# A change to a kernel

A Trainium2 kernel in raw Bass. Each change is traced through the code before it is run; then its result is given, and at the end why.

## The inputs

From the reference program:

~~~python
kernel_name = 'mk_gnn_preln_d4_gnn_r32_425d8b'
~~~

The reference program's inputs, by name, type and shape:

~~~text
x: float32 [50000, 64]
src: int32 [50000]
dst: int32 [50000]
edge_attr_8: float32 [50000, 8]
L1_gnn_pp_W: float32 [64, 64]
L1_gnn_pp_b: float32 [64]
L1_gnn_pi_W1: float32 [128, 64]
L1_gnn_pi_b1: float32 [64]
L1_gnn_pi_W2: float32 [64, 512]
L1_gnn_ii_W: float32 [64, 64]
L1_gnn_ii_b: float32 [64]
L2_gnn_W0: float32 [64, 64]
L2_gnn_eps0: float32 []
L2_gnn_W1: float32 [64, 64]
L2_gnn_eps1: float32 []
L2_gnn_Wm: float32 [64, 64]
L3_gnn_W1: float32 [128, 64]
L3_gnn_b1: float32 [64]
L3_gnn_W2: float32 [128, 64]
L3_gnn_b2: float32 [64]
~~~

## The kernel

This version passes the check below. Parts that the changes do not touch are left out, as marked.

~~~python
import concourse.bass as bass
from concourse import mybir
from contextlib import ExitStack
P = 128
NODES = 50000
EDGES = 50000
D = 64
COLS = 392
NPAD = P * COLS
BCOLS = 4
BLOCKS = COLS // BCOLS
BW = BCOLS * P
ETILES = 392
EPAD = P * ETILES
TILES = ETILES + BLOCKS
SLOTS = P * TILES
BASIS = 8
FS = 3 + BASIS
# ... lines 19 to 25 stand in the diff
G4 = 4
# ... lines 27 to 33 stand in the diff
    f16, bf16 = mybir.dt.float16, mybir.dt.bfloat16
    ALU, ACT, AX = mybir.AluOpType, mybir.ActivationFunctionType, mybir.AxisListType
    ds = bass.ds
# ... lines 37 to 45 stand in the diff
        def sb(name, shape, dt=f32):
            return ctx.enter_context(nc.sbuf_tensor(name, shape, dt))
# ... lines 48 to 54 stand in the diff
        w_sb = sb("w_sb", [P, len(W_NAMES) * P])
        small64 = sb("small64", [D, D + 512])
        vmix = sb("vmix", [D, BASIS * D])
        vecs = sb("vecs", [P, 4 * D + 4])
        key_s, key_d = sb("key_s", [P, TILES]), sb("key_d", [P, TILES])
        idx_s, idx_d = sb("idx_s", [P, TILES], i32), sb("idx_d", [P, TILES], i32)
        own_s = sb("own_s", [P, TILES], i32)
        basis = sb("basis", [P, TILES, BASIS])
# ... lines 63 to 69 stand in the diff
        lower16, ones16 = mats16[:, 0:P], mats16[:, P:2 * P]
        W = {n: w_sb[:, i * P:(i + 1) * P] for i, n in enumerate(W_NAMES)}
        b_pi1, b_ii, b_s1, b_s2 = (vecs[:, i * D:(i + 1) * D] for i in range(4))
        b_pp, ep0, ep1 = (vecs[:, 4 * D + i:4 * D + i + 1] for i in range(3))
        phase_end = sem("phase_end")
        const_in, edges_in, filled = sem("const_in"), sem("edges_in"), sem("filled")
        dve_step = sem("dve_step")
        deg_oh, deg_mm = sem("deg_oh"), sem("deg_mm")
        pe_prep, dve_prep, act_prep = sem("pe_prep"), sem("dve_prep"), sem("act_prep")
        rk_oh = [sem(f"rk_oh{s}") for s in range(2)]
        rk_mm = [sem(f"rk_mm{s}") for s in range(2)]
        rk_row = [sem(f"rk_row{s}") for s in range(2)]
        rk_pay = [sem(f"rk_pay{s}") for s in range(2)]
        rk_cum = [sem(f"rk_cum{s}") for s in range(2)]
        rk_dve = sem("rk_dve")
        sent = [[sem(f"sent{s}{u}") for u in range(G4)] for s in range(2)]
        issuing = sem("issuing")
        tab_in = sem("tab_in")
        staged = sem("staged")
        got = [sem(f"got{h}") for h in range(2)]
        got_tile = [sem(f"got_tile{u}") for u in range(U)]
        got_tile2 = [sem(f"got_tile2_{u}") for u in range(U)]
        part_hi, part_r1, part_mid, part_r2, parts_ready = (
            sem(n) for n in ("part_hi", "part_r1", "part_mid", "part_r2", "parts_ready"))
        msg_hi, msg_r1, msg_mid, msg_r2 = (sem(n) for n in ("msg_hi", "msg_r1", "msg_mid", "msg_r2"))
# ... lines 95 to 109 stand in the diff
            phase_no[name] = phase_no.get(name, 0) + 1
            e.drain().then_inc(phase_end, 1)
            e.wait_ge(phase_end, 5 * phase_no[name])
        def wait_past(e, s, v):
            if isinstance(v, int) and v <= 0:
                return
            e.wait_ge(s, v)
        o = 0
        def scratch(n):
            nonlocal o
            o += n
            return acc[:, o - n:o]
# ... lines 122 to 132 left out
        wo = 0
# ... lines 134 to 168 left out
        def prep_vector(e):
            steps = [0]
            def step(ins):
                steps[0] += 1
                ins.then_inc(dve_step, 1)
                e.wait_ge(dve_step, steps[0])
# ... lines 175 to 231 left out
            for s in range(2):
                ins = v.tensor_scalar(cmp16[0:BLOCKS, s * TILES:(s + 1) * TILES], iota16[0:BLOCKS, 0:TILES],
# ... lines 234 to 236 left out
            for s in range(2):
                ins = v.tensor_scalar(block_at[0:1, s, :].rearrange("p (k u) -> p k u", u=8)[:, :, 0:HU],
# ... lines 239 to 252 left out
            def link(ins, before):
                n[0] += 1
                ins.then_inc(rk_dve, 1)
                e.wait_ge(rk_dve, before + n[0])
# ... lines 257 to 304 left out
        def prep_tensor(e):
            mm = nc.tensor.matmul
# ... lines 307 to 319 left out
            for s in range(2):
                ins = mm(PS[0:BLOCKS, 1024 + s:1025 + s], degb[:, s * BLOCKS:(s + 1) * BLOCKS], ones32,
                         start=True, stop=True)
            ins.then_inc(pe_prep, 1)
            e.wait_ge(dve_prep, 3)
            for s in range(2):
                mm(PS[0:BLOCKS, 1536 + s:1537 + s], pre_inc, tl[0:BLOCKS, s:s + 1], start=True, stop=True)
                ins = mm(PS[:, 2048 + s * BLOCKS:2048 + (s + 1) * BLOCKS], tl_w[0:BLOCKS, s * P:(s + 1) * P],
                         pre_exc, start=True, stop=True)
            ins.then_inc(pe_prep, 1)
            e.wait_ge(dve_prep, 4)
            for s in range(2):
                ins = mm(PS[:, 2560 + 512 * s:2560 + 512 * s + TILES], ones16[0:BLOCKS, :],
                         cmp16[0:BLOCKS, s * TILES:(s + 1) * TILES], start=True, stop=True)
            ins.then_inc(pe_prep, 1)
            for b in range(BASIS):
                ins = mm(PS[0:D, 3584 + b * D:3584 + (b + 1) * D], small64[:, D + b * D:D + (b + 1) * D],
                         small64[:, 0:D], start=True, stop=True)
            ins.then_inc(pe_prep, 1)
# ... lines 339 to 357 left out
        def prep_gpsimd(e):
            e.wait_ge(filled, 32)
            def group(g):
                for s in range(2):
                    e.wait_ge(rk_row[s], g + 1)
                    e.wait_ge(rk_pay[s], g + 1)
                    e.sem_inc(issuing, 1)
# ... lines 365 to 378 left out
        wp = 0
        def ring(n, dt=f32):
# ... lines 381 to 383 left out
            a = work[:, wp - words:wp]
            return a if dt == f32 else a.bitcast(dt)
        HALVES = TILES // HU
        LOOPS = TILES // U
        LAG = 7
        stage = [ring(HU + 1, i32) for _ in range(2)]
        stage2 = [ring(HU + 1, i32) for _ in range(2)]
        rows = [ring(HU * D) for _ in range(2)]
        rows2 = [ring(HU * D) for _ in range(2)]
        parts = [ring(HU * 3 * D, bf16) for _ in range(2)]
        onehot = [ring(BW, bf16) for _ in range(2)]
        iota_w = iota16[:, 0:BW]
        h_r = [ring(D) for _ in range(2)]
        ht_r = [ring(P) for _ in range(2)]
# ... lines 398 to 404 stand in the diff
                self.t0, self.h0 = k * TILES, k * HALVES
                self.g0 = plain * LOOPS * 16 * HU
                self.s0 = plain * HALVES
        def sums(par):
            return PS[:, 512 * par:512 * par + BCOLS * D]
        def tile_sum(e, q, t, par, part3):
            e.wait_ge(onehot_ready, q.t0 + t + 1)
            wait_past(e, added, q.t0 + t - 1)
            for j in range(BCOLS):
                for k in range(3):
                    ins = nc.tensor.matmul(sums(par)[:, j * D:(j + 1) * D], onehot[par][:, j * P:(j + 1) * P],
                                           part3[:, k * D:(k + 1) * D], start=(k == 0), stop=(k == 2))
            ins.then_inc(sum_ready, 1)
# ... lines 418 to 421 left out
        def add_tile(e, q, t, par, where):
# ... lines 423 to 425 left out
            nc.vector.tensor_tensor(a, a, sums(par), ALU.add).then_inc(added, 1)
# ... lines 427 to 429 left out
        def pass_gpsimd(e, q):
            def body(i):
                for h in range(2):
# ... lines 433 to 435 left out
                    e.sem_inc(issuing, 1)
                    for u in range(HU):
                        if q.table2 is not None:
                            wait_past(e, h_ready, (i - 1) * U + h * HU + u + 1)
                            e.sem_inc(issuing, 1)
# ... lines 441 to 450 left out
        def pass_scalar(e, q):
            def stage_half(half, h):
                e.copy(stage[h][:, 0:HU], q.idx[:, ds(half * HU, HU)]).then_inc(staged, 1)
            def split(i, h, stages):
# ... lines 455 to 457 left out
                e.wait_ge(got[h], q.g0 + 16 * HU * (i + 1))
                wait_past(e, sum_ready, q.t0 + (half - 1) * HU)
                e.copy(hi, r).then_inc(part_hi, 1)
# ... lines 461 to 463 left out
                e.copy(mid, r).then_inc(part_mid, 1)
                e.wait_ge(part_r2, q.s0 + half + 1)
                e.copy(lo, r).then_inc(parts_ready, 1)
# ... lines 467 to 485 left out
        def pass_vector(e, q, regs):
            def rest(half, h, k):
                got_part, signal = ((part_hi, part_r1), (part_mid, part_r2))[k]
                r = rows[h].rearrange("p (u d) -> p u d", d=D)
                part = parts[h].rearrange("p (u k d) -> p u k d", k=3, d=D)[:, :, k, :]
                e.wait_ge(got_part, q.s0 + half + 1)
                nc.vector.tensor_tensor(r, r, part, ALU.subtract).then_inc(signal, 1)
            def half_step(half, h, splits, last=False):
                at = load_blocks(e, q, half - 1, regs)
# ... lines 495 to 509 left out
        def edge_tensor(e, q):
            mm = nc.tensor.matmul
            def turn(t, par):
                e.wait_ge(h_ready, t + 1)
                wait_past(e, ht_ready, t - 1)
                mm(PS[0:D, 1024 + 512 * par:1024 + 512 * par + P], h_r[par], ident,
                   start=True, stop=True).then_inc(ht_mm, 1)
# ... lines 517 to 540 left out
        def edge_scalar(e, q):
# ... lines 542 to 554 left out
            def next_part(t, slot, k, ready, signal):
                e.wait_ge(ready, t + 1)
                e.copy(msg_part[slot][:, k * D:(k + 1) * D], msg_r[slot]).then_inc(signal, 1)
            def late(t, u):
                first, last = (t, t) if isinstance(t, int) else (LAG, 0)
# ... lines 560 to 581 left out
        def edge_vector(e, q, regs):
# ... lines 583 to 585 left out
            def ends(t, u, i):
# ... lines 587 to 590 left out
                v.tensor_tensor(h_r[u % 2], rows[u // HU][:, r], rows2[u // HU][:, r], ALU.add).then_inc(h_ready, 1)
            def weigh(t, par):
                e.wait_ge(z_mm, t + 1)
                v.tensor_tensor(zb_r[par][:, 0:BASIS * D].rearrange("p (b c) -> p b c", b=BASIS),
                                PS[:, 2048 + 512 * par:2560 + 512 * par].rearrange("p (b c) -> p b c", b=BASIS),
                                basis[:, ds(t, 1), :].rearrange("p o b -> p (o b)").unsqueeze(2).to_broadcast([P, BASIS, D]),
                                ALU.mult).then_inc(z_used, 1)
                e.wait_ge(z_used, t + 1)
                wait_past(e, msg_hi, t - 1)
                v.tensor_reduce(pre_r[par], zb_r[par].rearrange("p (b c) -> p c b", c=D), AX.X,
                                ALU.add).then_inc(pre_ready, 1)
            def rest(t, slot, k, ready, signal):
                e.wait_ge(ready, t + 1)
                v.tensor_tensor(msg_r[slot], msg_r[slot], msg_part[slot][:, k * D:(k + 1) * D],
                                ALU.subtract).then_inc(signal, 1)
            def late(t, u, where):
                first, last = (t, t) if isinstance(t, int) else (LAG, 0)
# ... lines 608 to 617 left out
            def half_step(i, h):
                half = 2 * i + h
                at = None if isinstance(half, int) and half == 0 else load_blocks(e, q, half - 1, regs)
                for u in range(h * HU, (h + 1) * HU):
                    ends(i * U + u, u, i)
                    late(i * U + u, u, at and at[u % HU])
            half_step(0, 0)
            half_step(0, 1)
            with e.Fori(1, LOOPS) as i:
                half_step(i, 0)
                half_step(i, 1)
            at = load_blocks(e, q, HALVES - 1, regs)
            for u in range(LAG):
                late(TILES + u, TILES + u, at[u])
        def chunk_of(a, n):
# ... lines 633 to 963 stand in the diff
        def _(e):
            prep_sync(e)
            prep_sync_end(e)
            end_phase(e, "sync")
            for k, ph in enumerate(phases):
# ... lines 969 to 972 left out
        def _(e):
            prep_gpsimd(e)
            end_phase(e, "pool")
            for k, ph in enumerate(phases):
                dense_gpsimd(e, ph)
                end_phase(e, "pool")
                for q in passes[k]:
                    pass_gpsimd(e, q)
                end_phase(e, "pool")
        @block.scalar
        def _(e):
# ... lines 984 to 990 stand in the diff
                end_phase(e, "act")
        @block.tensor
        def _(e):
# ... lines 994 to 1000 stand in the diff
                end_phase(e, "pe")
        @block.vector
        def _(e):
            regs = [e.alloc_register(f"block_at_{u}") for u in range(8)]
            prep_vector(e)
            end_phase(e, "dve")
            for k, ph in enumerate(phases):
                dense_vector(e, ph, *vector_parts[k])
# ... lines 1009 to 1012 left out
def kernel(**inputs):
# ... lines 1014 to 1039 left out
    w1, s1, s2 = a["L1_gnn_pi_W1"], a["L3_gnn_W1"], a["L3_gnn_W2"]
# ... lines 1041 to 1047 left out
    arrays = {
# ... lines 1049 to 1055 left out
    arrays = {f"in_{n}": np.ascontiguousarray(v) for n, v in arrays.items()}
    args = [nc.dram_tensor(n, v.shape, mybir.dt.from_np(v.dtype), kind="ExternalInput").ap()
            for n, v in arrays.items()]
    args.append(nc.dram_tensor("out", (NPAD, D), mybir.dt.float32, kind="ExternalOutput").ap())
# ... lines 1060 to 1062 left out
~~~

## The check

Each version is built for the chip and then run in the instruction-level simulator with its race detector on. The run must end, and the outputs must be finite and agree with the reference within bounds. A version can fail by a data race, a semaphore race, a deadlock, NaN or inf, wrong values, a read of memory that it has not written, or a refusal by the build. The simulator fills memory that was never written with NaN and refuses most reads of bytes that still belong to an earlier tile.

## Change 1, to the kernel above

~~~diff
--- before.py
+++ after.py
@@ -19,7 +19,7 @@
 FD = 2
 U = 14
 HU = U // 2
-CC = 14
+CC = 8
 CHUNKS = COLS // CC
 CE = CC * D
 PAIRS = CC // 2
@@ -27,7 +27,7 @@
 GROUPS = ETILES // G4
 EPS = 1e-5
 CONST_COLS = 128 + 2 * 98
-W_NAMES = ["pp", "w1a", "w1b", "g0", "gm", "g1", "s1x", "s1a", "s2x", "s2a"]
+W_NAMES = ["pp", "w1a", "w1b", "g0", "g1", "gm", "s1a", "s1x", "s2a", "s2x"]
 def build_program(nc, x_in, src_in, dst_in, attr_in, consts32, consts16, weights, w2t, iiw,
                   vectors, out):
     f32, i32 = mybir.dt.float32, mybir.dt.int32
@@ -37,9 +37,10 @@
     def dram(name, shape):
         return nc.dram_tensor(name, shape, f32, kind="Internal").ap()
     tab_s, tab_d = dram("tab_s", [SLOTS, FS]), dram("tab_d", [SLOTS, FD])
-    t_g0, t_g1, t_a, t_c, t_h2, t_h1, t_h3, t_h4 = (
-        dram(n, [NPAD, D]) for n in ("t_g0", "t_g1", "t_a", "t_c", "t_h2", "t_h1", "t_h3", "t_h4"))
-    r_0, r_1, r_2, r_3, r_4, r_5 = (dram(n, [NPAD, D]) for n in ("r_0", "r_1", "r_2", "r_3", "r_4", "r_5"))
+    t_g0, t_g1, t_a, t_c, t_y0, t_y1, t_s1, t_s2 = (
+        dram(n, [NPAD, D]) for n in ("t_g0", "t_g1", "t_a", "t_c", "t_y0", "t_y1", "t_s1", "t_s2"))
+    r_0, r_1, r_2, r_3, r_4, r_5, r_6, r_s1 = (
+        dram(n, [NPAD, D]) for n in ("r_0", "r_1", "r_2", "r_3", "r_4", "r_5", "r_6", "r_s1"))
     def per_partition(t):
         return t.rearrange("(p c) d -> p (c d)", p=P)
     with ExitStack() as ctx:
@@ -48,7 +49,7 @@
         def sem(name):
             return ctx.enter_context(nc.semaphore(name))
         acc = sb("acc", [P, COLS * D])
-        work = sb("work", [P, 14 * CE])
+        work = sb("work", [P, 19 * CE])
         iota16 = sb("iota16", [P, 512], f16)
         mats16 = sb("mats16", [P, 2 * P], f16)
         c32 = sb("c32", [P, CONST_COLS])
@@ -63,7 +64,7 @@
         block_at = sb("block_at", [1, 2, TILES // HU * 8], i32)
         dinv, rdeg = sb("dinv", [P, COLS]), sb("rdeg", [P, COLS])
         zero = sb("zero", [P, 1])
-        st = sb("st", [P, 16, CC])
+        st = sb("st", [P, 4, CC])
         PS = ctx.enter_context(nc.psum_tensor("PS", [P, 4096], f32))
         ident = c32[:, 0:P]
         pre_inc, pre_exc = c32[0:BLOCKS, P:P + 98], c32[0:BLOCKS, P + 98:P + 196]
@@ -95,15 +96,14 @@
         onehot_ready, sum_ready, added = sem("onehot_ready"), sem("sum_ready"), sem("added")
         h_ready, ht_mm, ht_ready, z_mm, z_used, pre_ready, msg_ready = (
             sem(n) for n in ("h_ready", "ht_mm", "ht_ready", "z_mm", "z_used", "pre_ready", "msg_ready"))
-        loaded = [sem(f"loaded{h}") for h in range(2)]
-        stored = [sem(f"stored{h}") for h in range(2)]
-        n_dve = sem("n_dve")
-        in_used, out_ready, acc_used, cleared = (sem(n) for n in ("in_used", "out_ready", "acc_used", "cleared"))
+        in1_loaded, in2_loaded, stored1, stored2 = (
+            [sem(f"{n}_{h}") for h in range(2)] for n in ("in1_loaded", "in2_loaded", "stored1", "stored2"))
+        v1_step, v1_done, v2_done, e_done = (sem(n) for n in ("v1_step", "v1_done", "v2_done", "e_done"))
+        acc_used, cleared = sem("acc_used"), sem("cleared")
         centered, squared, var_ready, root_ready = (
             sem(n) for n in ("centered", "squared", "var_ready", "root_ready"))
-        mm_in = sem("mm_in")
-        turned, turned_sb, prod, prod_act = (sem(n) for n in ("turned", "turned_sb", "prod", "prod_act"))
-        prod2, prod3, prod_out = sem("prod2"), sem("prod3"), sem("prod_out")
+        x_ready, turned, turned_sb, multiplied = (sem(n) for n in ("x_ready", "turned", "turned_sb", "multiplied"))
+        pp_done, p1_ready = sem("pp_done"), sem("p1_ready")
         block = ctx.enter_context(nc.Block())
         phase_no = {}
         def end_phase(e, name):
@@ -398,7 +398,7 @@
         zb_r = [ring((BASIS + 1) * D) for _ in range(2)]
         pre_r = [ring(D) for _ in range(2)]
         msg_r = [ring(D) for _ in range(HU)]
-        assert wp <= 14 * CE
+        assert max(wo, wp) <= 19 * CE
         class Pass:
             def __init__(self, table, idx, key, side, k, plain, table2=None):
                 self.table, self.idx, self.key, self.side, self.table2 = table, idx, key, side, table2
@@ -633,331 +633,286 @@
             return a[:, ds(n * CE, CE)]
         def buf(k):
             return work[:, k * CE:(k + 1) * CE]
+        def two(k):
+            return [buf(k), buf(k + 1)]
         def c3(a):
             return a.rearrange("p (c d) -> p c d", d=D)
         def per_node(a, n):
             return a[:, ds(n * CC, CC)].unsqueeze(2).to_broadcast([P, CC, D])
         def feat(a):
             return a.unsqueeze(1).to_broadcast([P, CC, D])
-        IN0, IN1 = [buf(0), buf(1)], [buf(2), buf(3)]
-        OUT0, OUT1, OUT2 = [buf(4), buf(5)], [buf(6), buf(7)], [buf(8), buf(9)]
-        TMP0, TMP1, TMP2, TMP3 = buf(10), buf(11), buf(12), buf(13)
-        HALF = CHUNKS // 2
+        A0, A1, B0 = two(0), two(2), two(4)
+        O1, O2, O3 = two(6), two(8), two(10)
+        XIN, XT = two(12), two(14)
+        CEN, SQ, TMP = buf(16), buf(17), buf(18)
+        P1T = two(2)
+        TURNED = PS[:, 0:CE]
+        MULT = [[PS[:, 1024 * (h + 1) + 512 * k:1024 * (h + 1) + 512 * k + CE] for k in range(2)] for h in range(2)]
+        PP = PS[:, 512:512 + CE]
+        mean, var, rstd, root = (st[:, k, :] for k in range(4))
         class Phase:
-            def __init__(self, k, ins, outs, norm, prods, uses_acc=True):
-                self.k, self.ins, self.outs, self.norm, self.prods, self.uses_acc = k, ins, outs, norm, prods, uses_acc
-                self.c0 = k * CHUNKS
-        def over_chunks(e, chunk):
-            chunk(0, 0, 0)
-            chunk(0, 1, 1)
-            with e.Fori(1, HALF) as j:
-                chunk(j, 0, 2 * j)
-                chunk(j, 1, 2 * j + 1)
-        totals = dict(ld=0, st=0, ln=0, acc=0, mi=0)
+            def __init__(self, k, in1, in2, out1, out2, norm, uses_acc):
+                self.k, self.in1, self.in2, self.out1, self.out2 = k, in1, in2, out1, out2
+                self.norm, self.uses_acc = norm, uses_acc
+                self.prods = bool(out2)
+        counted = {"chunks": 0, "norm": 0, "acc": 0, "prods": 0}
+        moved = {name: [0, 0] for name in ("in1", "in2", "out1", "out2")}
         def plan(ph):
-            ph.ld0, ph.st0, ph.ln0, ph.acc0, ph.mi0 = (totals[x] for x in ("ld", "st", "ln", "acc", "mi"))
-            totals["ld"] += 16 * len(ph.ins) * HALF
-            totals["st"] += 16 * len(ph.outs) * HALF
-            totals["ln"] += CHUNKS if ph.norm else 0
-            totals["acc"] += CHUNKS if ph.uses_acc else 0
-            totals["mi"] += CHUNKS if ph.prods else 0
+            ph.c0, ph.ln0, ph.acc0, ph.m0 = counted.values()
+            for name, times in zip(counted, (1, ph.norm, ph.uses_acc, ph.prods)):
+                counted[name] += CHUNKS * times
+            ph.l1, ph.l2, ph.s1, ph.s2 = (list(at) for at in moved.values())
+            for at, arrays in zip(moved.values(), (ph.in1, ph.in2, ph.out1, ph.out2)):
+                for h in range(2):
+                    at[h] += 16 * len(arrays) * ((CHUNKS + 1 - h) // 2)
             return ph
+        def exists(n):
+            return not isinstance(n, int) or 0 <= n < CHUNKS
+        def over_chunks(e, step):
+            for n in range(-3, 2):
+                step(n, n % 2, n // 2)
+            with e.Fori(1, CHUNKS // 2 - 1) as j:
+                step(2 * j, 0, j)
+                step(2 * j + 1, 1, j)
+            for n in range(CHUNKS // 2 * 2 - 2, CHUNKS):
+                step(n, n % 2, n // 2)
         def dense_sync(e, ph):
-            bufs_in, bufs_out = [IN0, IN1], [OUT0, OUT1, OUT2]
-            def load(n, h):
-                wait_past(e, in_used, ph.c0 + n - 1 if not (isinstance(n, int) and n < 2) else 0)
-                for a, t in zip(bufs_in, ph.ins):
-                    e.dma_start(a[h], chunk_of(per_partition(t), n)).then_inc(loaded[h], 16)
-            def store(n, h):
-                e.wait_ge(out_ready, ph.c0 + n + 1)
-                for a, t in zip(bufs_out, ph.outs):
-                    e.dma_start(chunk_of(per_partition(t), n), a[h]).then_inc(stored[h], 16)
-            load(0, 0)
-            load(1, 1)
-            store(0, 0)
-            with e.Fori(1, HALF) as j:
-                load(2 * j, 0)
-                store(2 * j - 1, 1)
-                load(2 * j + 1, 1)
-                store(2 * j, 0)
-            store(CHUNKS - 1, 1)
+            def load1(n, h, j):
+                wait_past(e, v1_done, ph.c0 + n - 1 if not (isinstance(n, int) and n < 2) else 0)
+                for a, t in zip((A0, A1), ph.in1):
+                    e.dma_start(a[h], chunk_of(per_partition(t), n)).then_inc(in1_loaded[h], 16)
+            def load2(n, h, j):
+                wait_past(e, v2_done, ph.m0 + n - 1 if not (isinstance(n, int) and n < 2) else 0)
+                for a, t in zip((B0,), ph.in2):
+                    e.dma_start(a[h], chunk_of(per_partition(t), n)).then_inc(in2_loaded[h], 16)
+            def store1(n, h):
+                e.wait_ge(v1_done, ph.c0 + n + 1)
+                for a, t in zip((O1, O2), ph.out1):
+                    e.dma_start(chunk_of(per_partition(t), n), a[h]).then_inc(stored1[h], 16)
+            def store2(n, h):
+                e.wait_ge(v2_done, ph.m0 + n + 1)
+                e.wait_ge(e_done, ph.m0 + n + 1)
+                for a, t in zip((O2, O3), ph.out2):
+                    e.dma_start(chunk_of(per_partition(t), n), a[h]).then_inc(stored2[h], 16)
+            def step(n, h, j):
+                if exists(n + 3):
+                    load1(n + 3, 1 - h, j)
+                if exists(n + 2) and ph.out1:
+                    store1(n + 2, h)
+                if exists(n + 1) and ph.in2:
+                    load2(n + 1, 1 - h, j)
+                if exists(n) and ph.out2:
+                    store2(n, h)
+            over_chunks(e, step)
             for h in range(2):
-                e.wait_ge(stored[h], ph.st0 + 16 * len(ph.outs) * HALF)
+                n = (CHUNKS + 1 - h) // 2
+                if ph.out1:
+                    e.wait_ge(stored1[h], ph.s1[h] + 16 * len(ph.out1) * n)
+                if ph.out2:
+                    e.wait_ge(stored2[h], ph.s2[h] + 16 * len(ph.out2) * n)
         def dense_gpsimd(e, ph):
-            if not ph.uses_acc:
+            if not ph.uses_acc or ph.k == LAST:
                 return
-            def chunk(j, h, n):
-                e.wait_ge(acc_used, ph.acc0 + n + 1)
-                e.tensor_copy(chunk_of(acc, n), zero[:, 0:1].to_broadcast([P, CE])).then_inc(cleared, 1)
-            over_chunks(e, chunk)
-        def dense_vector(e, ph, first_part, last_part):
+            def step(n, h, j):
+                if exists(n):
+                    e.wait_ge(acc_used, ph.acc0 + n + 1)
+                    e.tensor_copy(chunk_of(acc, n), zero[:, 0:1].to_broadcast([P, CE])).then_inc(cleared, 1)
+            over_chunks(e, step)
+        def dense_vector(e, ph, v1, v2):
             v = nc.vector
-            count = [0]
-            def chunk(j, h, n, before):
-                count[0] = 0
+            per_chunk = []
+            def run_v1(n, h):
+                count = [0]
+                before = link_base[0] + (per_chunk[0] * n if per_chunk else 0)
                 def link(ins):
                     count[0] += 1
-                    ins.then_inc(n_dve, 1)
-                    e.wait_ge(n_dve, before + count[0])
-                e.wait_ge(loaded[h], ph.ld0 + 16 * len(ph.ins) * (j + 1))
-                wait_past(e, stored[h], ph.st0 + 16 * len(ph.outs) * j)
-                first_part(e, ph, v, h, n, link)
-                last_part(e, ph, v, h, n, link)
-                return count[0]
-            base = dve_total[0]
-            k = chunk(0, 0, 0, base)
-            assert chunk(0, 1, 1, base + k) == k
-            with e.Fori(1, HALF) as j:
-                chunk(j, 0, 2 * j, base + 2 * j * k)
-                chunk(j, 1, 2 * j + 1, base + 2 * j * k + k)
-            dve_total[0] += k * CHUNKS
-        dve_total = [0]
-        mean, var, rstd = st[:, 0, :], st[:, 1, :], st[:, 2, :]
-        root = st[:, 3, :]
+                    ins.then_inc(v1_step, 1)
+                    e.wait_ge(v1_step, before + count[0])
+                v1(e, ph, v, n, h, link)
+                per_chunk.append(count[0])
+                assert len(set(per_chunk)) == 1
+            def step(n, h, j):
+                if exists(n + 2):
+                    j1 = j + 1
+                    e.wait_ge(in1_loaded[h], ph.l1[h] + 16 * len(ph.in1) * (j1 + 1))
+                    if ph.out1:
+                        wait_past(e, stored1[h], ph.s1[h] + 16 * len(ph.out1) * j1)
+                    if ph.prods:
+                        wait_past(e, turned, ph.m0 + n + 1)
+                    run_v1(n + 2, h)
+                if exists(n) and ph.prods:
+                    if ph.in2:
+                        e.wait_ge(in2_loaded[h], ph.l2[h] + 16 * len(ph.in2) * (j + 1))
+                    wait_past(e, stored2[h], ph.s2[h] + 16 * len(ph.out2) * j)
+                    e.wait_ge(multiplied, ph.m0 + n + 1)
+                    v2(e, ph, v, n, h)
+            over_chunks(e, step)
+            link_base[0] += per_chunk[0] * CHUNKS
+        link_base = [0]
         def bc(a):
             return a.unsqueeze(2).to_broadcast([P, CC, D])
-        def normalise(e, ph, v, n, link, src, dst, cen):
+        def normalise(e, ph, v, n, link, src, dst):
             link(v.tensor_reduce(mean, c3(src), AX.X, ALU.add))
             link(v.tensor_scalar(mean, mean, 1.0 / D, None, ALU.mult))
-            v.tensor_tensor(c3(cen), c3(src), bc(mean), ALU.subtract).then_inc(centered, 1)
+            v.tensor_tensor(c3(CEN), c3(src), bc(mean), ALU.subtract).then_inc(centered, 1)
             e.wait_ge(squared, ph.ln0 + n + 1)
-            link(v.tensor_reduce(var, c3(TMP1), AX.X, ALU.add))
+            link(v.tensor_reduce(var, c3(SQ), AX.X, ALU.add))
             v.tensor_scalar(var, var, 1.0 / D, EPS, ALU.mult, ALU.add).then_inc(var_ready, 1)
             e.wait_ge(root_ready, ph.ln0 + n + 1)
             link(v.reciprocal(rstd, root))
-            link(v.scalar_tensor_tensor(c3(dst), c3(cen), 0.0, bc(rstd), ALU.max, ALU.mult))
-        def norm_scalar(e, ph, n):
-            e.wait_ge(centered, ph.ln0 + n + 1)
-            e.activation(TMP1, TMP0, ACT.Square).then_inc(squared, 1)
-            e.wait_ge(var_ready, ph.ln0 + n + 1)
-            e.activation(root, var, ACT.Sqrt).then_inc(root_ready, 1)
-        def nothing(*a):
-            pass
-        def p0_last(e, ph, v, h, n, link):
-            x = IN0[h]
-            normalise(e, ph, v, n, link, x, TMP2, TMP0)
-            link(v.tensor_tensor(c3(OUT0[h]), c3(TMP2), per_node(dinv, n), ALU.mult))
-            v.scalar_tensor_tensor(OUT1[h], TMP2, 1.0 / 3.0, x, ALU.mult, ALU.add).then_inc(out_ready, 1)
-            e.wait_ge(out_ready, ph.c0 + n + 1)
-            e.sem_inc(in_used, 1)
-        def p1_last(e, ph, v, h, n, link):
-            v.tensor_tensor(c3(TMP2), c3(chunk_of(acc, n)), per_node(dinv, n), ALU.mult).then_inc(acc_used, 1)
+            return v.scalar_tensor_tensor(c3(dst), c3(CEN), 0.0, bc(rstd), ALU.max, ALU.mult)
+        def finish(e, ph, n):
+            if ph.prods:
+                e.wait_ge(x_ready, ph.m0 + n + 1)
+            e.sem_inc(v1_done, 1)
+        def p0_v1(e, ph, v, n, h, link):
+            x = A0[h]
+            link(normalise(e, ph, v, n, link, x, TMP))
+            link(v.tensor_tensor(c3(O1[h]), c3(TMP), per_node(dinv, n), ALU.mult))
+            link(v.scalar_tensor_tensor(O2[h], TMP, 1.0 / 3.0, x, ALU.mult, ALU.add))
+            finish(e, ph, n)
+        def p1_v1(e, ph, v, n, h, link):
+            v.tensor_tensor(c3(TMP), c3(chunk_of(acc, n)), per_node(dinv, n), ALU.mult).then_inc(acc_used, 1)
             e.wait_ge(acc_used, ph.acc0 + n + 1)
-            link(v.tensor_tensor(c3(OUT0[h]), c3(TMP2), per_node(dinv, n), ALU.mult))
-            v.scalar_tensor_tensor(OUT1[h], TMP2, 1.0 / 3.0, IN0[h], ALU.mult, ALU.add).then_inc(out_ready, 1)
-            e.wait_ge(out_ready, ph.c0 + n + 1)
-            e.sem_inc(in_used, 1)
-        def p2_first(e, ph, v, h, n, link):
-            v.tensor_tensor(c3(TMP2), c3(chunk_of(acc, n)), per_node(dinv, n), ALU.mult).then_inc(acc_used, 1)
+            link(v.tensor_tensor(c3(O1[h]), c3(TMP), per_node(dinv, n), ALU.mult))
+            link(v.scalar_tensor_tensor(O2[h], TMP, 1.0 / 3.0, A0[h], ALU.mult, ALU.add))
+            finish(e, ph, n)
+        def p2_v1(e, ph, v, n, h, link):
+            v.tensor_tensor(c3(TMP), c3(chunk_of(acc, n)), per_node(dinv, n), ALU.mult).then_inc(acc_used, 1)
             e.wait_ge(acc_used, ph.acc0 + n + 1)
-            link(v.scalar_tensor_tensor(TMP2, TMP2, 1.0 / 3.0, IN0[h], ALU.mult, ALU.add))
-            normalise(e, ph, v, n, link, TMP2, TMP3, TMP0)
-            e.sem_inc(mm_in, 1)
-            link(v.tensor_tensor(OUT0[h], TMP2, TMP3, ALU.add))
-            e.sem_inc(in_used, 1)
-        def p2_last(e, ph, v, h, n, link):
-            e.wait_ge(prod3, n + 1)
-            ac = PS[:, 2048:2048 + PAIRS * 256].rearrange("p (g s c) -> p g s c", s=2, c=P)
-            v.tensor_tensor(OUT1[h].rearrange("p (g n d) -> p g n d", n=2, d=D),
-                            ac[:, :, 0, :].rearrange("p g (n d) -> p g n d", d=D),
-                            b_pi1.unsqueeze(1).unsqueeze(1).to_broadcast([P, PAIRS, 2, D]), ALU.add)
-            link(v.tensor_copy(OUT2[h].rearrange("p (g c) -> p g c", c=P), ac[:, :, 1, :]))
-            e.sem_inc(prod_out, 1)
-            e.sem_inc(out_ready, 1)
-        def turn_chunk(srcs, at):
-            for k, s in enumerate(srcs):
+            link(v.scalar_tensor_tensor(TMP, TMP, 1.0 / 3.0, A0[h], ALU.mult, ALU.add))
+            normalise(e, ph, v, n, link, TMP, XIN[h]).then_inc(x_ready, 1)
+            e.wait_ge(x_ready, ph.m0 + n + 1)
+            link(v.tensor_tensor(O1[h], TMP, XIN[h], ALU.add))
+            finish(e, ph, n)
+        def p2_v2(e, ph, v, n, h):
+            v.tensor_tensor(c3(O2[h]), c3(MULT[h][0]), feat(b_pi1), ALU.add).then_inc(v2_done, 1)
+        def p3_v1(e, ph, v, n, h, link):
+            v.tensor_tensor(O1[h], chunk_of(acc, n), A0[h], ALU.add).then_inc(acc_used, 1)
+            e.wait_ge(acc_used, ph.acc0 + n + 1)
+            normalise(e, ph, v, n, link, O1[h], XIN[h]).then_inc(x_ready, 1)
+            finish(e, ph, n)
+        def p3_v2(e, ph, v, n, h):
+            v.tensor_copy(O2[h], MULT[h][0]).then_inc(v2_done, 1)
+        def p4_v1(e, ph, v, n, h, link):
+            v.scalar_tensor_tensor(TMP, A0[h], ep0, chunk_of(acc, n), ALU.mult, ALU.add).then_inc(acc_used, 1)
+            e.wait_ge(acc_used, ph.acc0 + n + 1)
+            v.tensor_scalar(XIN[h], TMP, 0.0, None, ALU.max).then_inc(x_ready, 1)
+            finish(e, ph, n)
+        def p4_v2(e, ph, v, n, h):
+            v.scalar_tensor_tensor(O3[h], MULT[h][1], 0.5, B0[h], ALU.mult, ALU.add).then_inc(v2_done, 1)
+        def p5_v1(e, ph, v, n, h, link):
+            v.scalar_tensor_tensor(TMP, A0[h], ep1, chunk_of(acc, n), ALU.mult, ALU.add).then_inc(acc_used, 1)
+            e.wait_ge(acc_used, ph.acc0 + n + 1)
+            link(v.tensor_scalar(TMP, TMP, 0.0, 0.5, ALU.max, ALU.mult))
+            link(v.tensor_tensor(O1[h], TMP, A1[h], ALU.add))
+            normalise(e, ph, v, n, link, O1[h], XIN[h]).then_inc(x_ready, 1)
+            finish(e, ph, n)
+        def p5_v2(e, ph, v, n, h):
+            v.tensor_tensor(c3(O3[h]), c3(MULT[h][1]), feat(b_s1), ALU.add).then_inc(v2_done, 1)
+        def p6_v1(e, ph, v, n, h, link):
+            v.tensor_tensor(c3(TMP), c3(chunk_of(acc, n)), per_node(rdeg, n), ALU.mult).then_inc(acc_used, 1)
+            e.wait_ge(acc_used, ph.acc0 + n + 1)
+            link(v.tensor_tensor(TMP, TMP, A0[h], ALU.add))
+            v.tensor_scalar(XIN[h], TMP, 0.0, None, ALU.max).then_inc(x_ready, 1)
+            finish(e, ph, n)
+        def p6_v2(e, ph, v, n, h):
+            v.tensor_tensor(O3[h], MULT[h][1], B0[h], ALU.add).then_inc(v2_done, 1)
+        def p7_v1(e, ph, v, n, h, link):
+            v.tensor_tensor(c3(TMP), c3(chunk_of(acc, n)), per_node(rdeg, n), ALU.mult).then_inc(acc_used, 1)
+            e.wait_ge(acc_used, ph.acc0 + n + 1)
+            link(v.tensor_tensor(TMP, TMP, A0[h], ALU.add))
+            link(v.tensor_tensor(c3(O1[h]), c3(TMP), feat(b_s2), ALU.add))
+            finish(e, ph, n)
+        def dense_tensor(e, ph, weights_of):
+            mm = nc.tensor.matmul
+            def turn(n, h):
+                e.wait_ge(x_ready, ph.m0 + n + 1)
+                wait_past(e, turned_sb, ph.m0 + n)
                 for g in range(PAIRS):
-                    ins = nc.tensor.transpose(PS[:, at + 1024 * k + g * P:at + 1024 * k + (g + 1) * P],
-                                              s[:, g * P:(g + 1) * P], ident)
-            return ins
-        def p2_tensor(e, ph):
-            mm = nc.tensor.matmul
-            def chunk(j, h, n):
-                e.wait_ge(mm_in, ph.mi0 + n + 1)
-                wait_past(e, turned_sb, n)
-                turn_chunk([TMP3], 0).then_inc(turned, 1)
-                e.wait_ge(turned_sb, n + 1)
-                wait_past(e, prod_act, n)
-                mm(PS[:, 1024:1536], W["pp"], OUTT[:, 0:512], start=True, stop=True)
-                mm(PS[:, 1536:1024 + CE], W["pp"], OUTT[:, 512:CE], start=True, stop=True).then_inc(prod, 1)
-                e.wait_ge(prod_act, n + 1)
-                wait_past(e, prod_out, n)
+                    ins = nc.tensor.transpose(TURNED[:, g * P:(g + 1) * P], XIN[h][:, g * P:(g + 1) * P], ident)
+                ins.then_inc(turned, 1)
+            def multiply(n, h, src, w):
+                wait_past(e, v2_done, ph.m0 + n - 1)
+                wait_past(e, e_done, ph.m0 + n - 1)
                 for g in range(PAIRS):
-                    ins = mm(PS[:, 2048 + g * 256:2048 + (g + 1) * 256], P1T[:, g * P:(g + 1) * P],
-                             w_sb[:, P:3 * P], start=True, stop=True)
-                ins.then_inc(prod3, 1)
-            over_chunks(e, chunk)
-        OUTT, P1T = IN1[0], IN1[1]
-        def p2_scalar(e, ph):
-            def chunk(j, h, n):
-                norm_scalar(e, ph, n)
-                e.wait_ge(turned, n + 1)
-                wait_past(e, prod, n)
-                e.copy(OUTT, PS[:, 0:CE]).then_inc(turned_sb, 1)
-                e.wait_ge(prod, n + 1)
-                wait_past(e, prod3, n)
-                e.activation(P1T, PS[:, 1024:1024 + CE], ACT.Tanh, bias=b_pp).then_inc(prod_act, 1)
-            over_chunks(e, chunk)
-        def p3_last(e, ph, v, h, n, link):
-            v.tensor_tensor(OUT1[h], chunk_of(acc, n), IN0[h], ALU.add).then_inc(acc_used, 1)
-            e.wait_ge(acc_used, ph.acc0 + n + 1)
-            e.sem_inc(in_used, 1)
-            normalise(e, ph, v, n, link, OUT1[h], OUT0[h], TMP0)
-            e.sem_inc(out_ready, 1)
-        def gin_first(ep):
-            def part(e, ph, v, h, n, link):
-                v.scalar_tensor_tensor(TMP3, IN0[h], ep, chunk_of(acc, n), ALU.mult, ALU.add).then_inc(mm_in, 1)
-                e.wait_ge(mm_in, ph.mi0 + n + 1)
-                e.sem_inc(acc_used, 1)
-            return part
-        def p4_last(e, ph, v, h, n, link):
-            e.wait_ge(prod3, CHUNKS + n + 1)
-            v.scalar_tensor_tensor(OUT1[h], PS[:, 3072:3072 + CE], 0.5, IN1[h], ALU.mult, ALU.add).then_inc(prod_out, 1)
-            e.wait_ge(prod_out, CHUNKS + n + 1)
-            e.sem_inc(in_used, 1)
-        def p4_tensor(e, ph):
-            mm = nc.tensor.matmul
-            c0 = CHUNKS
-            def chunk(j, h, n):
-                e.wait_ge(mm_in, ph.mi0 + n + 1)
-                wait_past(e, turned_sb, c0 + n)
-                turn_chunk([TMP3], 0).then_inc(turned, 1)
-                e.wait_ge(turned_sb, c0 + n + 1)
-                wait_past(e, prod_act, c0 + n)
-                mm(PS[:, 1024:1536], W["g0"], TMP0[:, 0:512], start=True, stop=True)
-                mm(PS[:, 1536:1024 + CE], W["g0"], TMP0[:, 512:CE], start=True, stop=True)
-                for g in range(PAIRS):
-                    ins = mm(PS[:, 2048 + g * P:2048 + (g + 1) * P], TMP0[:, g * P:(g + 1) * P], W["g0"],
-                             start=True, stop=True)
-                ins.then_inc(prod, 1)
-                e.wait_ge(prod_act, c0 + n + 1)
-                wait_past(e, prod_out, c0 + n)
-                for g in range(PAIRS):
-                    ins = mm(PS[:, 3072 + g * P:3072 + (g + 1) * P], TMP1[:, g * P:(g + 1) * P], W["gm"],
-                             start=True, stop=True)
-                ins.then_inc(prod3, 1)
-            over_chunks(e, chunk)
-        def p4_scalar(e, ph):
-            c0 = CHUNKS
-            def chunk(j, h, n):
-                e.wait_ge(turned, c0 + n + 1)
-                wait_past(e, prod, c0 + n)
-                e.copy(TMP0, PS[:, 0:CE]).then_inc(turned_sb, 1)
-                e.wait_ge(prod, c0 + n + 1)
-                wait_past(e, prod3, c0 + n)
-                wait_past(e, stored[h], ph.st0 + 16 * len(ph.outs) * j)
-                e.activation(TMP1, PS[:, 1024:1024 + CE], ACT.Relu)
-                e.activation(OUT0[h], PS[:, 2048:2048 + CE], ACT.Relu).then_inc(prod_act, 1)
-                e.wait_ge(prod_out, c0 + n + 1)
-                e.wait_ge(prod_act, c0 + n + 1)
-                e.sem_inc(out_ready, 1)
-            over_chunks(e, chunk)
-        def p5_last(e, ph, v, h, n, link):
-            e.wait_ge(prod_act, 2 * CHUNKS + n + 1)
-            v.tensor_tensor(OUT1[h], TMP2, IN1[h], ALU.add).then_inc(prod_out, 1)
-            e.wait_ge(prod_out, 2 * CHUNKS + n + 1)
-            e.sem_inc(in_used, 1)
-            normalise(e, ph, v, n, link, OUT1[h], OUT0[h], TMP0)
-            e.sem_inc(out_ready, 1)
-        OTH = OUT2[0]
-        def p5_tensor(e, ph):
-            mm, c0 = nc.tensor.matmul, 2 * CHUNKS
-            def chunk(j, h, n):
-                e.wait_ge(mm_in, ph.mi0 + n + 1)
-                wait_past(e, turned_sb, c0 + n)
-                turn_chunk([TMP3], 0).then_inc(turned, 1)
-                e.wait_ge(turned_sb, c0 + n + 1)
-                wait_past(e, prod_act, c0 + n)
-                for g in range(PAIRS):
-                    ins = mm(PS[:, 1024 + g * P:1024 + (g + 1) * P], OTH[:, g * P:(g + 1) * P], W["g1"],
-                             start=True, stop=True)
-                ins.then_inc(prod, 1)
-            over_chunks(e, chunk)
-        def p5_scalar(e, ph):
-            c0 = 2 * CHUNKS
-            def chunk(j, h, n):
-                e.wait_ge(turned, c0 + n + 1)
-                wait_past(e, prod, c0 + n)
-                e.copy(OTH, PS[:, 0:CE]).then_inc(turned_sb, 1)
-                e.wait_ge(prod, c0 + n + 1)
-                wait_past(e, prod_out, c0 + n)
-                e.activation(TMP2, PS[:, 1024:1024 + CE], ACT.Relu, scale=0.5).then_inc(prod_act, 1)
-                norm_scalar(e, ph, n)
-            over_chunks(e, chunk)
-        def sage_first(e, ph, v, h, n, link):
-            v.tensor_tensor(c3(TMP3), c3(chunk_of(acc, n)), per_node(rdeg, n), ALU.mult).then_inc(mm_in, 1)
-            e.wait_ge(mm_in, ph.mi0 + n + 1)
-            e.sem_inc(acc_used, 1)
-        def sage_tensor(wx, wa, c0):
-            mm = nc.tensor.matmul
-            def run(e, ph):
-                def chunk(j, h, n):
-                    e.wait_ge(mm_in, ph.mi0 + n + 1)
-                    wait_past(e, turned_sb, c0 + n)
-                    turn_chunk([IN0[h], TMP3], 0).then_inc(turned, 1)
-                    e.wait_ge(turned_sb, c0 + n + 1)
-                    wait_past(e, prod_out, c0 + n)
-                    for g in range(PAIRS):
-                        o_ = PS[:, 2048 + g * P:2048 + (g + 1) * P]
-                        mm(o_, TMP0[:, g * P:(g + 1) * P], W[wx], start=True, stop=False)
-                        ins = mm(o_, TMP1[:, g * P:(g + 1) * P], W[wa], start=False, stop=True)
-                    ins.then_inc(prod, 1)
-                over_chunks(e, chunk)
+                    for k, name in enumerate(w):
+                        ins = mm(MULT[h][k][:, g * P:(g + 1) * P], src[:, g * P:(g + 1) * P], W[name],
+                                 start=True, stop=True)
+                ins.then_inc(multiplied, 1)
+            def step(n, h, j):
+                if ph.k == 2:
+                    if exists(n):
+                        e.wait_ge(turned_sb, ph.m0 + n + 1)
+                        wait_past(e, p1_ready, n)
+                        mm(PP, W["pp"], XT[h], start=True, stop=True).then_inc(pp_done, 1)
+                    if exists(n + 1):
+                        turn(n + 1, 1 - h)
+                    if exists(n):
+                        e.wait_ge(p1_ready, n + 1)
+                        multiply(n, h, P1T[h], weights_of)
+                    return
+                if exists(n + 1):
+                    turn(n + 1, 1 - h)
+                if exists(n):
+                    e.wait_ge(turned_sb, ph.m0 + n + 1)
+                    multiply(n, h, XT[h], weights_of)
+            over_chunks(e, step)
+        def dense_scalar(e, ph, evacuate):
+            def norm_part(n):
+                e.wait_ge(centered, ph.ln0 + n + 1)
+                e.activation(SQ, CEN, ACT.Square).then_inc(squared, 1)
+                e.wait_ge(var_ready, ph.ln0 + n + 1)
+                e.activation(root, var, ACT.Sqrt).then_inc(root_ready, 1)
+            def copy_turned(n, h):
+                e.wait_ge(turned, ph.m0 + n + 1)
+                wait_past(e, pp_done if ph.k == 2 else multiplied, (0 if ph.k == 2 else ph.m0) + n - 1)
+                e.copy(XT[h], TURNED).then_inc(turned_sb, 1)
+            def step(n, h, j):
+                if exists(n + 1) and ph.prods:
+                    copy_turned(n + 1, 1 - h)
+                if ph.k == 2 and exists(n):
+                    e.wait_ge(pp_done, n + 1)
+                    wait_past(e, multiplied, ph.m0 + n - 1)
+                    e.activation(P1T[h], PP, ACT.Tanh, bias=b_pp).then_inc(p1_ready, 1)
+                if exists(n + 2) and ph.norm:
+                    norm_part(n + 2)
+                if exists(n) and ph.prods:
+                    e.wait_ge(multiplied, ph.m0 + n + 1)
+                    wait_past(e, stored2[h], ph.s2[h] + 16 * len(ph.out2) * j)
+                    evacuate(e, n, h)
+            if ph.prods or ph.norm:
+                over_chunks(e, step)
+        def evac(which, out_bufs):
+            def run(e, n, h):
+                e.copy(out_bufs[h], MULT[h][which]).then_inc(e_done, 1)
             return run
-        def sage_scalar(c0, last):
-            def run(e, ph):
-                def chunk(j, h, n):
-                    e.wait_ge(turned, c0 + n + 1)
-                    wait_past(e, prod, c0 + n)
-                    e.copy(TMP0, PS[:, 0:CE])
-                    e.copy(TMP1, PS[:, 1024:1024 + CE]).then_inc(turned_sb, 1)
-                    if not last:
-                        e.wait_ge(prod_out, c0 + n + 1)
-                        wait_past(e, stored[h], ph.st0 + 16 * len(ph.outs) * j)
-                        e.activation(OUT0[h], TMP2, ACT.Relu).then_inc(out_ready, 1)
-                over_chunks(e, chunk)
-            return run
-        def p6_last(e, ph, v, h, n, link):
-            e.wait_ge(prod, 3 * CHUNKS + n + 1)
-            wait_past(e, out_ready, ph.c0 + n)
-            v.tensor_tensor(c3(TMP2), c3(PS[:, 2048:2048 + CE]), feat(b_s1), ALU.add).then_inc(prod_out, 1)
-            e.wait_ge(prod_out, 3 * CHUNKS + n + 1)
-            e.sem_inc(in_used, 1)
-        def p7_last(e, ph, v, h, n, link):
-            link(v.tensor_tensor(c3(TMP2), c3(IN1[h]), feat(b_s2), ALU.add))
-            e.wait_ge(prod, 4 * CHUNKS + n + 1)
-            v.tensor_tensor(OUT0[h], PS[:, 2048:2048 + CE], TMP2, ALU.add).then_inc(prod_out, 1)
-            e.wait_ge(prod_out, 4 * CHUNKS + n + 1)
-            e.sem_inc(in_used, 1)
-            e.sem_inc(out_ready, 1)
-        def norm_only_scalar(e, ph):
-            over_chunks(e, lambda j, h, n: norm_scalar(e, ph, n))
+        def evac_none(e, n, h):
+            e.sem_inc(e_done, 1)
         phases = [
-            plan(Phase(0, [x_in], [t_g0, r_0], True, False, False)),
-            plan(Phase(1, [r_0], [t_g1, r_1], False, False)),
-            plan(Phase(2, [r_1], [r_2, t_a, t_c], True, True)),
-            plan(Phase(3, [r_2], [t_h2, r_3], True, False)),
-            plan(Phase(4, [t_h2, r_3], [t_h1, r_4], False, True)),
-            plan(Phase(5, [t_h1, r_4], [t_h3, r_5], True, True)),
-            plan(Phase(6, [t_h3], [t_h4], False, True)),
-            plan(Phase(7, [t_h4, r_5], [out], False, True)),
+            plan(Phase(0, [x_in], [], [t_g0, r_0], [], True, False)),
+            plan(Phase(1, [r_0], [], [t_g1, r_1], [], False, True)),
+            plan(Phase(2, [r_1], [], [r_2], [t_a, t_c], True, True)),
+            plan(Phase(3, [r_2], [], [r_3], [t_y0], True, True)),
+            plan(Phase(4, [t_y0], [r_3], [], [t_y1, r_4], False, True)),
+            plan(Phase(5, [t_y1, r_4], [], [r_5], [t_s1, r_s1], True, True)),
+            plan(Phase(6, [r_s1], [r_5], [], [t_s2, r_6], False, True)),
+            plan(Phase(7, [r_6], [], [out], [], False, True)),
         ]
-        vector_parts = [(nothing, p0_last), (nothing, p1_last), (p2_first, p2_last), (nothing, p3_last),
-                        (gin_first(ep0), p4_last), (gin_first(ep1), p5_last), (sage_first, p6_last),
-                        (sage_first, p7_last)]
-        scalar_parts = [norm_only_scalar, nothing, p2_scalar, norm_only_scalar, p4_scalar, p5_scalar,
-                        sage_scalar(3 * CHUNKS, False), sage_scalar(4 * CHUNKS, True)]
-        tensor_parts = [nothing, nothing, p2_tensor, nothing, p4_tensor, p5_tensor,
-                        sage_tensor("s1x", "s1a", 3 * CHUNKS), sage_tensor("s2x", "s2a", 4 * CHUNKS)]
+        LAST = len(phases) - 1
+        vector_parts = [(p0_v1, None), (p1_v1, None), (p2_v1, p2_v2), (p3_v1, p3_v2), (p4_v1, p4_v2),
+                        (p5_v1, p5_v2), (p6_v1, p6_v2), (p7_v1, None)]
+        evacs = [None, None, evac(1, O3), evac_none, evac(0, O2), evac(0, O2), evac(0, O2), None]
+        products = [None, None, ("w1a", "w1b"), ("g0",), ("g1", "gm"), ("s1a", "s1x"), ("s2a", "s2x"), None]
         S, DD = (idx_s, key_s, 0), (idx_d, key_d, 1)
         passes = {
             0: [Pass(t_g0, *S, 0, 0), Pass(t_g0, *DD, 1, 1)],
             1: [Pass(t_g1, *S, 2, 2), Pass(t_g1, *DD, 3, 3)],
             2: [Pass(t_c, *S, 4, 4, t_a)],
-            3: [Pass(t_h2, *DD, 5, 4)],
-            4: [Pass(t_h1, *DD, 6, 5)],
-            5: [Pass(t_h3, *S, 7, 6)],
-            6: [Pass(t_h4, *S, 8, 7)],
+            3: [Pass(t_y0, *DD, 5, 4)],
+            4: [Pass(t_y1, *DD, 6, 5)],
+            5: [Pass(t_s1, *S, 7, 6)],
+            6: [Pass(t_s2, *S, 8, 7)],
             7: [],
         }
         @block.sync
@@ -984,7 +939,7 @@
             prep_scalar(e)
             end_phase(e, "act")
             for k, ph in enumerate(phases):
-                scalar_parts[k](e, ph)
+                dense_scalar(e, ph, evacs[k])
                 end_phase(e, "act")
                 for q in passes[k]:
                     (edge_scalar if q.table2 is not None else pass_scalar)(e, q)
@@ -994,7 +949,8 @@
             prep_tensor(e)
             end_phase(e, "pe")
             for k, ph in enumerate(phases):
-                tensor_parts[k](e, ph)
+                if ph.prods:
+                    dense_tensor(e, ph, products[k])
                 end_phase(e, "pe")
                 for q in passes[k]:
                     (edge_tensor if q.table2 is not None else pass_tensor)(e, q)
~~~

### Trace

1. The diff, hunk by hunk.
 - CC 14→8, so CHUNKS = 49 (odd), CE = 512, PAIRS = 4.
 - W_NAMES is reordered.
 - Four of the DRAM temporaries are renamed, and r_6 and r_s1 are added.
 - `work` becomes 19*CE = 9728 words (was 12544). `st` shrinks to 4 rows of 8.
 - New semaphores: in1/in2_loaded, stored1/2, v1_step, v1_done, v2_done, e_done, x_ready, multiplied, pp_done, p1_ready.
 - The assert becomes `max(wo, wp) <= 19 * CE`.
 - The dense phases become a pipeline: v1 two chunks ahead, turn one ahead, then multiply, v2 and evacuation.
 - Products move before aggregation (t_y0, t_y1, t_s1, t_s2).
 - The scalar and tensor blocks call `dense_scalar` and `dense_tensor`.

2. Space. The printed rings take 16 + 16 + 896 + 896 + 1344 + 512 + 128 + 256 + 1152 + 128 + 448 = 5792 words, below 9728. `wo` comes from lines that are left out, so the assert on it cannot be evaluated here. Total SBUF falls by about 12 KiB. `buf(18)` ends at 19*512 = 9728 exactly. The semaphore list grows by only a few.

3. Loop coverage. Static n = -3..1; Fori j = 1..22 gives n = 2..45; the tail is 46, 47, 48. Inside the loop n+3 reaches 48 at most, so `exists` returning True for a register is right. At n = 46, n+3 = 49 is skipped and n+2 = 48 runs. Parity: n = -3 has h = 1, and load1(0) uses 1-h = 0. For v1, j1 = j+1 is 0 at n = -2 and at n = -1 (since -1//2 = -1). In the tail n = 46 has j = 23, j1 = 24, and chunk 48 is the 25th even chunk: the wait is l1[0]+16*len*25. `plan` adds (49+1-h)//2 = 25 and 24, which agrees.

4. Is A0[h] overwritten early? load1(n) waits v1_done >= c0+n-1, which is chunk n-2 finished. v1_done is a bare `sem_inc`, which the sequencer may fire before datapath work completes. In p3, `finish` first waits x_ready for the last op and acc_used covers the add; in p0, p1 and p7 every op is linked or waited on; in p2 the last add is linked. Each sem_inc follows completed work.

5. DMA semaphores. Can two chunks' transfers fill one count? load1(n+2) waits v1_done of n, and v1(n) waited for the full count. store1(n+2) needs v1(n+2), which waited stored1 of n. stored2 is waited on by both v2 and evacuation before store2(n+2). load2(n+1) waits v2_done >= m0+n, chunk n-1. One batch per semaphore is in flight, and only full counts are used. At the end sync waits both stored sets to their totals.

6. Normalise scratch. CEN of n+1 is written after `squared` of n. SQ is rewritten only after a linked reduce. `var` is rewritten after root_ready, and root is rewritten after a linked reciprocal. `mean` is read by the centered op, whose completion is implied by `squared`. No stale same-engine read remains.

7. XIN, TURNED, XT. v1(n+2) writes XIN[h] after turned >= m0+n+1 (chunk n). turn(n) waits turned_sb >= m0+n (chunk n-1 copied out of bank 0). copy_turned(n) waits multiplied (pp_done in phase 2) >= base+n-1, chunk n-2, which last read XT[h]. p2's O1 add and the transposes both only read XIN. These counts all hold.

8. PSUM banks. TURNED is bank 0 and PP is bank 1; MULT h=0 is banks 2 and 3, h=1 is banks 4 and 5. The Trainium skill's PSUM page says any two engines on one bank and quadrant at once collide, even reading. Phase 2: v2 reads MULT[h][0], ACT reads [1]. Phases 4 to 6: ACT reads [0], v2 reads [1]. Phase 3: evac_none. multiply(n) waits v2_done and e_done >= m0+n-1, both readers of n-2. PP(n) waits p1_ready >= n. No pair shares a bank unordered, and each 512-wide fp32 output fills one bank.

9. Output buffers. Phase 2: O1 by v1, O2 by v2, O3 by ACT. Phases 4 to 6: O2 by ACT, O3 by v2, O1 by v1 in phase 5. store2 waits v2_done and e_done. P1T is A1, and phase 2 has one in1, so nothing loads there. tanh(n) waits multiplied >= m0+n-1 before reusing it.

10. Deadlock, phase 2, middle n = 10. Scalar: copy_turned(11), tanh(10), norm_part(12), evac(10). Tensor: PP(10), turn(11), multiply(10). Vector: v1(12), v2(10). PP(10) needs copy 10 and tanh 9, from scalar step 9. turn(11) needs x_ready of 11, vector step 9. copy 11, then tanh 10 and norm 12 follow; v1(12) needs chunk 10's turn from tensor step 9; multiply(10) needs tanh 10. Sync: load1(13) needs v1(11), store1(12) needs v1(12), load2(11) in phases 4 and 6 needs v2(9). All edges go backwards. First trip: step -2 has v1(0) and norm_part(0), with no product work ahead. Last trip: n = 48 has v2(48) and evac(48) only.

11. Link counts. `before` is base + k*n with k asserted equal, and link_base advances by k*49. In p4 k = 0 and `link` is never called, so its expression is unused.

12. acc. Phases 1 to 7 increment acc_used once per chunk after a read; gpsimd clears after acc0+n+1. The clear in phase 7 is dropped, where no pass follows. LAST is bound before the blocks run. 49*512 = 25088 covers acc exactly.

13. Mathematics. Aggregation is linear, so ep0*(h2@g0) + agg(h2@g0) equals the old z@g0. Phase 4: h1 = relu; O2 = h1@g1, O3 = 0.5*h1@gm + r_3. Phase 5: 0.5*relu(z) + r_4 = r_5, normalised; O2 = @s1a, O3 = @s1x + b_s1. Phase 6: mean + r_s1, relu; O2 = @s2a, O3 = @s2x + r_5. Phase 7 adds b_s2. The row scaling by rdeg commutes with the weights. Store lists match zip order: (O1, O2) and (O2, O3).

14. The weight reorder. `W` is looked up by name, but the host packing of `weights` is in lines left out. If it packs by W_NAMES the order follows; a fixed literal order would swap g1 with gm and the sage pairs, giving wrong values. The module-level list fits packing by name, which is not proven.

15. Operands. Each v2 takes at most one PSUM input, ACT reads PSUM and writes fp32 SBUF, and gpsimd touches SBUF only.

16. Weighing. No printed line gives a fault. The riskiest new access is ACT and Vector draining MULT[h] while the tensor engine refills it; `wait_past(e, e_done, ph.m0 + n - 1)` beside the v2_done wait closes it. What remains is unseen: `wo` against 9728, any prep use of `st`, and the host packing. The forecast is a pass.

Verdict before the run: it passes the check (chance of passing: 85 in 100).

### Result

The version passed the check.

## Why change 1 passed

A near version failed with a data race:

~~~text
RaceCondition: Single-core race (core 0)
WRITE(work) without proper synchronization with prior op READ(work) which is DVE instruction #13998, but this WRITE is only synchronized with DVE instructions through #13997.
Prior Instruction I-13745 : DVE TensorScalarPtr wait:S[acc_used]>=148 out=[dt.float32@work_set+6144:[[9728, 128], [1, 512]]] in=[dt.float32@work_set+9216:[[9728, 128], [1, 512]], 0] op0=AluOpType.max reverse0=False op1=AluOpType.bypass reverse1=False apply_transpose=False is_tensor_scalar_addr=False is_scalar_tensor_tensor=False is_tensor_tensor_scan=False negate_second_output=False  update:S[x_ready]++1
[cut]
~~~

From that version to this one:

~~~diff
--- before.py
+++ after.py
@@ -99,6 +99,5 @@
         in1_loaded, in2_loaded, stored1, stored2 = (
             [sem(f"{n}_{h}") for h in range(2)] for n in ("in1_loaded", "in2_loaded", "stored1", "stored2"))
-        v1_step, v1_done, out1_ready, v2_done, e_done = (
-            sem(n) for n in ("v1_step", "v1_done", "out1_ready", "v2_done", "e_done"))
+        v1_step, v1_done, v2_done, e_done = (sem(n) for n in ("v1_step", "v1_done", "v2_done", "e_done"))
         acc_used, cleared = sem("acc_used"), sem("cleared")
         centered, squared, var_ready, root_ready = (
@@ -688,5 +687,5 @@
                     e.dma_start(a[h], chunk_of(per_partition(t), n)).then_inc(in2_loaded[h], 16)
             def store1(n, h):
-                e.wait_ge(out1_ready, ph.c0 + n + 1)
+                e.wait_ge(v1_done, ph.c0 + n + 1)
                 for a, t in zip((O1, O2), ph.out1):
                     e.dma_start(chunk_of(per_partition(t), n), a[h]).then_inc(stored1[h], 16)
@@ -764,7 +763,7 @@
             return v.scalar_tensor_tensor(c3(dst), c3(CEN), 0.0, bc(rstd), ALU.max, ALU.mult)
         def finish(e, ph, n):
+            if ph.prods:
+                e.wait_ge(x_ready, ph.m0 + n + 1)
             e.sem_inc(v1_done, 1)
-            if ph.out1:
-                e.sem_inc(out1_ready, 1)
         def p0_v1(e, ph, v, n, h, link):
             x = A0[h]
~~~

The tightest place is the same-engine reuse of the single `TMP` buffer in phases 4 and 6. `p4_v1` ends with `v.tensor_scalar(XIN[h], TMP, 0.0, None, ALU.max).then_inc(x_ready, 1)` and has no `link`. The next chunk's first Vector instruction writes `TMP` again. In `finish`, `e.wait_ge(x_ready, ph.m0 + n + 1)` holds that write until the read has completed.

The near version lacks this wait. Its message names a Vector `max` that reads word 9216 = 18*512 (`TMP`) and writes 6144 = 12*512 (`XIN[0]`). Its wait `acc_used>=148` is 147+0+1: phase 4, chunk 0. The later write is cut from the message. It is likely chunk 1's `scalar_tensor_tensor(TMP, ...)`, since only Vector writes `TMP` in that phase. That write is synchronised through #13997 and the read is #13998, one short.

The rule comes from the message: the checker wants a wait or an explicit drain between a Vector read and a later Vector write of the same bytes, even though both are on one engine. The Trainium skill's VectorE page measures only a missing wait for read-after-write; whether the near version harms a chip was not run. Dropping `out1_ready` costs nothing: `v1_done` was incremented at the same point where `ph.out1` holds, and also in phases 4 and 6, which `ph.c0` counts and `out1_ready` did not, so `store1` needs `v1_done` from phase 5 on.

The trace in hindsight. The forecast was right. Step 4 came nearest: it quotes the `x_ready` wait in `finish`, but only for p3 and for `v1_done`. No step follows `TMP` from one chunk to the next in phases 4 and 6; the near version's message names phase 4. Step 6 closes with "No stale same-engine read remains" after listing only the normalise scratch.

Step 10 is false: "n = 48 has v2(48) and evac(48) only". That step also runs `PP(48)`, the Tanh, `multiply(48)` and `store2(48)`. The deadlock finding stands.

Steps 2, 14 and 16 rested on left-out lines. The pass settles that `wo` fits 9728 and that the host's weight packing gives right values.

To carry over. When chunks are pipelined through one single-buffered scratch, check that the last instruction reading it is waited on before the next chunk's first write, even on the same engine, especially in the branches that have no chained waits.
